# A change to a kernel

A Trainium2 kernel in raw Bass for eight cores. Each change is traced through the code before it is run; then its result is given, and at the end why.

## The inputs

From the reference program:

~~~python
kernel_name = 'mk_seq_preln_d1_jaxref_1024_ed2715'
def setup_inputs(seed: int = 0):
    np.random.seed(seed)
    _w = jnp.asarray
    def _L0_attn_setup():
        import jax, jax.numpy as jnp
        import numpy as np
        B, S, E, H = (2, 2048, 1024, 16)
        D = E // H
        key = jax.random.key(seed)
        ks = jax.random.split(key, 8)
        hidden_states = jax.random.normal(ks[0], (B, S, E), dtype=jnp.float32)
        Wq = jax.random.normal(ks[1], (E, E), dtype=jnp.float32) * 0.02
        Wk = jax.random.normal(ks[2], (E, E), dtype=jnp.float32) * 0.02
        Wv = jax.random.normal(ks[3], (E, E), dtype=jnp.float32) * 0.02
        bq = jnp.zeros((E,), jnp.float32)
        bk = jnp.zeros((E,), jnp.float32)
        bv = jnp.zeros((E,), jnp.float32)
        eye = jnp.eye(E, dtype=jnp.float32)
        Wfq = eye + jax.random.normal(ks[4], (E, E), dtype=jnp.float32) * 0.02
        Wfk = eye + jax.random.normal(ks[5], (E, E), dtype=jnp.float32) * 0.02
        bfq = jnp.zeros((E,), jnp.float32)
        bfk = jnp.zeros((E,), jnp.float32)
        return dict(hidden_states=hidden_states, Wq=Wq, bq=bq, Wk=Wk, bk=bk, Wv=Wv, bv=bv, Wfq=Wfq, bfq=bfq, Wfk=Wfk, bfk=bfk)
    _L0_attn_in = _L0_attn_setup()
    def _L0_ffn_setup():
        import jax, jax.numpy as jnp
        import numpy as np
        HIDDEN = 1024
        INNER = 4096
        def _weight_quant(w):
            scale = 1.0 / jnp.clip(jnp.mean(jnp.abs(w)), 1e-05)
            wq = jnp.clip(jnp.round(w * scale), -1.0, 1.0) / scale
            return w + jax.lax.stop_gradient(wq - w)
        def _act_quant(x):
            scale = 127.0 / jnp.clip(jnp.max(jnp.abs(x), axis=-1, keepdims=True), 1e-05)
            xq = jnp.clip(jnp.round(x * scale), -128.0, 127.0) / scale
            return x + jax.lax.stop_gradient(xq - x)
        def _bitlinear(x, w):
            return jnp.einsum('bsi,oi->bso', _act_quant(x), _weight_quant(w))
        key = jax.random.key(seed)
        k0, k1, k2, k3 = jax.random.split(key, 4)
        x = jax.random.normal(k0, (4, 2048, HIDDEN), dtype=jnp.float32)
        w_gate = jax.random.normal(k1, (INNER, HIDDEN), dtype=jnp.float32) / np.sqrt(HIDDEN)
        w_up = jax.random.normal(k2, (INNER, HIDDEN), dtype=jnp.float32) / np.sqrt(HIDDEN)
        w_down = jax.random.normal(k3, (HIDDEN, INNER), dtype=jnp.float32) / np.sqrt(INNER)
        return {'x': x, 'w_gate': w_gate, 'w_up': w_up, 'w_down': w_down}
    _L0_ffn_in = _L0_ffn_setup()
    _d = {
        "L0_attn_hidden_states": _L0_attn_in["hidden_states"],
        "L0_attn_Wq": _L0_attn_in["Wq"],
        "L0_attn_bq": _L0_attn_in["bq"],
        "L0_attn_Wk": _L0_attn_in["Wk"],
        "L0_attn_bk": _L0_attn_in["bk"],
        "L0_attn_Wv": _L0_attn_in["Wv"],
        "L0_attn_bv": _L0_attn_in["bv"],
        "L0_attn_Wfq": _L0_attn_in["Wfq"],
        "L0_attn_bfq": _L0_attn_in["bfq"],
        "L0_attn_Wfk": _L0_attn_in["Wfk"],
        "L0_attn_bfk": _L0_attn_in["bfk"],
        "L0_ffn_w_gate": _L0_ffn_in["w_gate"],
        "L0_ffn_w_up": _L0_ffn_in["w_up"],
        "L0_ffn_w_down": _L0_ffn_in["w_down"],
    }
    _x0 = _d["L0_attn_hidden_states"]
    _d["L0_attn_hidden_states"] = jax.random.normal(jax.random.fold_in(jax.random.key(seed), 1), (4, 4096, 1024), dtype=_x0.dtype)
    del _x0
    return _d
~~~

## The kernel

This version passes the check below. Parts that the changes do not touch are left out, as marked.

~~~python
import numpy as np
import ml_dtypes
import concourse.bass as bass
import concourse.mybir as mybir
from concourse.bass_utils import run_bass_kernel_spmd
from contextlib import ExitStack
F32 = mybir.dt.float32
F16 = mybir.dt.float16
BF16 = mybir.dt.bfloat16
I32 = mybir.dt.int32
F8 = mybir.dt.float8e4
AX = mybir.AxisListType.X
ALU = mybir.AluOpType
ACTF = mybir.ActivationFunctionType
bfd = ml_dtypes.bfloat16
D = 1024
CH = D // 128
DI = 4096
NPAIR = 8
PSTR = 130
EPS = 1e-5
TQ = 16
TKV = 32
NQ = TQ * 128
ROUND32 = 12582912.0
ROUND16 = 1536.0
DEFER = 5
NE = 8
NWST = 4
NWF = 3
NP1 = 0
NTAIL = 4
NRET = 3
NPRE = 3
LAG = 3
AD = 5
FD = 4
NXF = 6
class Queue:
    def __init__(self, e, sems):
        self.e, self.sems, self.met, self.held, self.n = e, sems, {}, None, 0
    def wait_ge(self, name, value):
        if value <= self.met.get(name, 0):
            return
        self.met[name] = value
        if self.held:
            self.e.wait_ge(*self.held)
        self.held = (self.sems[name], value)
    def put(self, inst, done=None, by=1):
        if self.held:
            inst.wait_op(self.held[0], self.held[1], "sem-ge")
            self.held = None
        if done:
            inst.then_inc(self.sems[done], by)
        return inst
    def tick(self, inst, own):
        self.put(inst, own)
        self.n += 1
        return self.n
    def after(self, own, n):
        self.wait_ge(own, n)
SEMS = """
# ... lines 63 to 72 left out
def build_nc():
    nc = bass.Bass("TRN2", target_bir_lowering=False,
                   dynamic_dma_scratch_size=1024)
    def ext(name, shape, dt=F32):
        return nc.dram_tensor(name, shape, dt, kind="ExternalInput")
# ... lines 78 to 84 left out
    y_out = nc.dram_tensor("y", [NQ, D], F32, kind="ExternalOutput")
    s_eq = nc.dram_tensor("s_eq", [TQ * D, 128], BF16, kind="Internal")
    s_aq = nc.dram_tensor("s_aq", [TQ * D, 128], BF16, kind="Internal")
    s_hq = nc.dram_tensor("s_hq", [TQ * DI, 128], BF16, kind="Internal")
    top = [1152]
    def region(size):
        top[0] += size
        assert top[0] <= 229344, top[0]
        return top[0] - size
    def sb(name, n, dt, off):
        return nc.alloc_sbuf_tensor_at(name, [128, n], dt, offset=off)
# ... lines 96 to 130 left out
    wcq = sb("wcq", CH * D, BF16, rWC)
# ... lines 132 to 146 left out
    NEQ = len(eqs)
    def eq_buf(t):
        return xT_of(TQ + t) if t > TQ - DEFER else eqs[t % NEQ]
# ... lines 150 to 164 left out
    kvs = sb("kvs", NPAIR * PSTR, BF16, rKV)
# ... lines 166 to 171 left out
    def hqT_at(t, c):
        if t % 3 < 2:
            b = (hqTa, hqTb)[t % 3]
        else:
            b, c = (hqTc, hqTd)[c // 16], c % 16
        return b, c * 128
    def turn(t):
        return t - 1 if t > 1 else 0
    def xf(t, a=0, b=D):
        if t == 1:
            return xone[:, a:b]
        s = turn(t) % NXF
        r = xr if s < 4 else xr2
        s = s % 4
        return r[:, s * D + a:s * D + b]
    def xh_of(i):
        return xhs[i % 2 if i < NE else 0]
    def xT_of(i):
        return xTs[i if i < NE else (i - NE) % 5]
    def vraw(i):
        return vra[:, i * D:(i + 1) * D] if i < 4 else vrb[i - 4][...]
    st = ExitStack()
    ps = st.enter_context(nc.psum_tensor("ps", [128, 4096], F32))
    S = {n: st.enter_context(nc.semaphore(n)) for n in SEMS}
    AB = [ps[:, 0:1024], ps[:, 1024:2048], ps[:, 3072:4096]]
    G = [ps[:, 0:512], ps[:, 512:1024]]
    U = [ps[:, 1024:1536], ps[:, 1536:2048]]
    T = ps[:, 2048:2560]
    Tb, Th = T.bitcast(BF16), T.bitcast(F16)
    KB = [ps[:, 2560:3072], ps[:, 3072:3584], ps[:, 3584:4096]]
    def bank4(i):
        return ps[:, 1024 * i:1024 * i + 512].bitcast(BF16)
    wnat3 = wnat[...].rearrange("p (j d) -> p j d", d=D)
    def rows(name, j, dst):
        return (name, j, w_in[name].ap()[j * 128:(j + 1) * 128, :],
                lambda s: s, dst[:, j * D:(j + 1) * D])
    def block(b, h):
        return ("wk", 2 * b + h,
                w_in["wk"].ap()[h * 512:(h + 1) * 512,
                                b * 256:(b + 1) * 256]
                .rearrange("(j p) c -> p j c", p=128),
                lambda s: s.rearrange("p (j c) -> p j c", c=256),
                wnat3[:, 4 * h:4 * h + 4, b * 256:(b + 1) * 256])
# ... lines 215 to 219 left out
    NC = len(pieces)
    NV = 24
    piece_no = {(c[0], c[1]): n for n, c in enumerate(pieces)}
    EARLY = (NV, NV + 1, NV + 2, NV + 4)
    def slot_of(n):
        return stage[:, (n % 8) * D:(n % 8 + 1) * D]
    def on_dve(n):
        return n >= 8 and (n % 2 == 0 if n < NV else n % 4 != 3)
    def cast_by(n):
        if n >= NV and n % 4 == 1:
            return "castp"
        return "castv" if on_dve(n) else "casta"
# ... lines 232 to 235 left out
    def cast_of(name, j):
        return cast_at[piece_no[name, j]]
    WI = [wg_in, wu_in, wd_in]
    def unit_src(w, u):
        if w < 2:
            c, h = u // 2, u % 2
            return WI[w].ap()[c * 128:(c + 1) * 128, h * 2048:(h + 1) * 2048]
        return wd_in.ap()[u * 256:(u + 1) * 256, :].rearrange(
            "(c p) i -> p c i", p=128)
    def unit_dst(w, u):
        return (wg8, wu8, wd8)[w][:, u * 2048:(u + 1) * 2048]
# ... lines 247 to 254 left out
    NA = len(units)
    units += [(1, 2, u) for u in range(NP1, 16)] + [(2, 2, u) for u in range(16)]
    unit_no = {k: n for n, k in enumerate(units)}
    NU = len(units)
    cq_slot = {5 + m: m for m in range(9)}
    slot_q = {i: i - TQ for i in range(TQ, TKV - DEFER)}
    late_q = list(range(TQ - DEFER, TQ))
# ... lines 262 to 291 left out
    for n, s in enumerate(wslot_of):
        if s is None:
            loaded[n] = (f"dR{units[n][1]}{units[n][2]}", 16)
        else:
            same = [m for m in range(n) if wslot_of[m] == s]
            prev_in_slot[n] = same[-1] if same else None
            loaded[n] = (f"dW{s}", 16 * len(same) + 16)
    last_x = max(m for m in range(NU) if wslot_of[m] == NWST - 1)
    last_w = max(unit_no[2, w, u] for w in range(2) for u in range(16))
    scaled = {n: sum(1 for m in range(n + 1) if units[m][0] == 2)
              for n in range(NU)}
    order_of_scale = {1: 1, 0: 2, 2: 3}
    def wslot(n):
        s = wslot_of[n]
        if s is None:
            k = units[n][2] - 16 + NRET
            return keep[units[n][1]][:, k * 2048:(k + 1) * 2048]
        return wst[:, s * 2048:(s + 1) * 2048]
    def start_unit(q, n):
        p_, w, u = units[n]
        dst = wslot(n)
        if w == 2:
            dst = dst.rearrange("p (c i) -> p c i", i=D)
        if wslot_of[n] is None:
            if w == 0:
                q.wait_ge("BK", 2)
            else:
                q.wait_ge(*cast_at[NC - 1])
                q.wait_ge(*cast_at[NC - 2])
                q.wait_ge(*cast_at[NC - 3])
        elif prev_in_slot[n] is not None:
            q.wait_ge("unit", prev_in_slot[n] + 1)
        q.put(q.e.dma_start(dst, unit_src(w, u)), loaded[n][0], 16)
    seq = [("V", i) for i in range(4, NE)] + [("CK", m) for m in range(CH)]
    seq += ["BK", ("K", 0), ("K", 1)]
    for i in range(TKV):
# ... lines 328 to 333 left out
        if i == TKV - 1:
            seq.append(("Q", late_q[0]))
        elif i:
            seq.append(("K", i + 1))
    seq.append(("Q", late_q[1]))
    seq.append(("Q", late_q[2]))
    bank_of = {k: n % 2 for n, k in enumerate(seq)}
    bank_of["Q", late_q[3]], bank_of["Q", late_q[4]] = 0, 2
    def raw_done(i):
        return ("VRv", 1) if i == 2 else ("VRa", i + 1 if i < 2 else i)
    def cke_done(m):
        return ("CKv" if m % 2 == 0 else "CKa", m // 2 + 1)
    def store_eq(q, t):
        q.put(q.e.dma_start(
            s_eq.ap()[t * D:(t + 1) * D, :].rearrange("(c n) k -> n c k", n=128),
            eq_buf(t)[...].rearrange("p (c k) -> p c k", k=128)),
            eqs_done(t)[0], 16)
    def x_done(i):
        return f"dX{i % 4}", 16 * (i // 4 + 1)
    def x2in_done(t):
        if t == 1:
            return "dXone", 16
        s, k = turn(t) % NXF, turn(t) // NXF
        return ((f"dX{s}", 16 * (8 + k + 1)) if s < 4 else
                (f"dF{s}", 16 * (k + 1)))
    def y_done(t):
        if t == 1:
            return "dYone", 16
        return f"dY{turn(t) % NXF}", 16 * (turn(t) // NXF + 1)
    def eqs_done(t):
        return f"dE{t % NEQ}", 16 * (t // NEQ + 1)
    def aq_done(t):
        return f"dB{t % 2}", 16 * ((t - AD) // 2 + 1)
    def eld_done(t):
        return f"dL{t % 2}", 16 * (t // 2 + 1)
    def ctx_bank(t, part):
        return KB[part] if t <= FD + 1 else (KB[0], T, KB[0])[part]
    def downs(t):
        return () if t < FD else range(FD - LAG + 1) if t == FD else (t - LAG,)
    lg1 = lg[:, D:2 * D]
    lq_at = {t: lg1 for t in range(TQ - DEFER + 1)}
# ... lines 375 to 378 left out
    def xsrc(i):
        t, src = (i, x_oth) if i < TQ else (i - TQ, x_own)
        return src.ap()[t * 128:(t + 1) * 128, :]
    def tensor(e):
        pe = Queue(e, S)
        free = [raw_done(0), raw_done(1), ("cm", 3)]
        t_free = [raw_done(2)]
        def product(key, lhs, rhs, freed, row=None):
            b = bank_of[key]
            pe.wait_ge(*free[b])
            free[b] = freed
            for h in range(2):
                if h == 1 and row:
                    xt(row)
                for c in range(CH):
                    pe.put(e.matmul(AB[b][:, 512 * h:512 * h + 512], lhs(c),
                                    rhs[:, c * D + 512 * h:c * D + 512 * h + 512],
                                    start=(c == 0), stop=(c == CH - 1)),
                           key[0] if h == 1 and c == CH - 1 else None)
        def x_lhs(i):
            x = xT_of(i)
            return lambda c: x[:, c * 128:c * 128 + 128]
        def col_lhs(m):
            return lambda c: wnat[:, c * D + m * 128:c * D + m * 128 + 128]
        def bias_sum(k, b):
            pe.wait_ge("bsum", CH * (k + 1))
            pe.wait_ge(*free[b])
            for h in range(2):
                pe.put(e.matmul(AB[b][:, 512 * h:512 * h + 512], ones[...],
                                bacc[:, 512 * h:512 * h + 512], start=True,
                                stop=True), "BK" if h else None)
        def transposes(i, out):
            pe.wait_ge("XH", i + 1)
            pe.wait_ge("ids", 16)
            for c in range(CH):
                pe.put(e.transpose(out[:, c * 128:(c + 1) * 128],
                                   xh_of(i)[:, c * 128:(c + 1) * 128], identb[...]),
                       "XT" if c == CH - 1 else None)
        def v4(i, j):
            pe.wait_ge("XTe", i + 1)
            pe.wait_ge(*cast_of("wvT", j))
            for h in range(2):
                pe.put(e.matmul(
                    ps[:, 1024 * i + 512 * h:1024 * i + 512 * h + 512],
                    xT_of(i)[:, j * 128:j * 128 + 128],
                    wv[:, j * D + 512 * h:j * D + 512 * h + 512],
                    start=(j == 0), stop=(j == CH - 1)),
                    "V" if h == 1 and j == CH - 1 else None)
        def xt(i):
            pe.wait_ge(*t_free[0])
            transposes(i, Tb)
            t_free[0] = ("XTe", i + 1)
        def kv(i):
            s = i % 2
            pe.wait_ge("VRv", 1)
            pe.wait_ge(*raw_done(3))
            pe.wait_ge("VC", i + 1)
            for pr in range(NPAIR):
                pe.put(e.matmul(
                    KB[pr // 3][:, PSTR * (pr % 3):PSTR * (pr % 3) + 129],
                    ek[:, s * D + pr * 128:s * D + pr * 128 + 128],
                    vst[:, s * 1040 + pr * PSTR:s * 1040 + pr * PSTR + 129],
                    start=(i == 0 and pr % 3 == 0),
                    stop=(i == TKV - 1 and pr in (2, 5, 7))),
                    "KV" if pr == NPAIR - 1 else None)
        def k_(i):
            pe.wait_ge("XTe", i + 1)
            pe.wait_ge(*cke_done(7))
            pe.wait_ge(*cke_done(6))
            product(("K", i), x_lhs(i), wck, ("TK", i + 1))
        def v_(i, row=None):
            pe.wait_ge("XTe", i + 1)
            product(("V", i), x_lhs(i), wv,
                    raw_done(i) if i < NE else ("VC", i + 1), row)
        def q_(t):
            pe.wait_ge("CQe", 8)
            product(("Q", t), x_lhs(TQ + t), wcq, ("TQ", t + 1))
        def mean(w):
            pe.wait_ge("msum", order_of_scale[w])
            pe.wait_ge(*t_free[0])
            pe.put(e.matmul(T[:, 0:1], ones[...], msum[:, w:w + 1], start=True,
                            stop=True), "MN")
            t_free[0] = ("mean", order_of_scale[w])
        x_in = [9.9, 12.9, 16.3, 21.1]
        w_in_at = [9.8, 11.4, 14.6, 16.2, 19.4, 21.0, 22.6, 24.2]
        order4 = [(x_in[i] - 1.4, i, -1) for i in range(4)]
        order4 += [(max(x_in[i], w_in_at[j]), i, j) for i in range(4)
                   for j in range(CH)]
        for _, i, j in sorted(order4):
            if j < 0:
                transposes(i, bank4(i))
            elif j < 6:
                v4(i, j)
        for i in (2, 0, 1, 3):
            v4(i, 6)
        v4(2, 7)
        v4(0, 7)
        v4(1, 7)
        xt(4)
        v4(3, 7)
        for i in range(4, NE):
            v_(i, i + 1 if i + 1 < NE else None)
        for m in range(CH):
            for j in (7, 6):
                pe.wait_ge(*cast_of("wfkT", j))
            for j in (2 * (m // 2), 2 * (m // 2) + 1):
                pe.wait_ge(*cast_of("wk", j))
            product(("CK", m), col_lhs(m), wfT, cke_done(m))
        bias_sum(0, bank_of["BK"])
        free[bank_of["BK"]] = ("BKe", 1)
        k_(0)
        k_(1)
        for i in range(TKV):
# ... lines 492 to 497 left out
            if i in cq_slot:
                m = cq_slot[i]
                if m < 8:
                    pe.wait_ge(*cast_of("wq", 7))
                    pe.wait_ge(*cast_of("wfqT", 7))
                    pe.wait_ge(*cast_of("wfqT", 6))
                    product(("CQ", m), col_lhs(m), wfT, ("CQe", m + 1))
                else:
                    bias_sum(1, bank_of["CQ", m])
# ... lines 507 to 509 left out
            if i == TKV - 1:
                q_(late_q[0])
            elif i:
                k_(i + 1)
            if i >= NE:
                kv(i)
            elif i:
                kv(i - 1)
            if NE <= i + 2 < TKV:
                xt(i + 2)
        q_(late_q[1])
        def ctx(t, part, bank):
            prs = range(3 * part, min(3 * part + 3, NPAIR))
            pe.wait_ge("kvsv", 1)
            pe.wait_ge("kvsa", 1)
            pe.wait_ge(*eld_done(t))
            for k, pr in enumerate(prs):
                pe.put(e.matmul(
                    bank[:, PSTR * k:PSTR * k + PSTR],
                    eld[t % 2][:, pr * 128:pr * 128 + 128],
                    kvs[:, pr * PSTR:pr * PSTR + PSTR],
                    start=(k == 0), stop=(pr in (2, 5, 7))),
                    "ctx" if pr in (2, 5, 7) else None)
        def aq_transposes(t):
            pe.wait_ge(*t_free[0])
            pe.wait_ge("idh", 16)
            pe.wait_ge("aq16", t + 1)
            for c in range(CH):
                pe.put(e.transpose(Th[:, c * 128:(c + 1) * 128],
                                   aq16[:, c * 128:(c + 1) * 128], identh[...]),
                       "AT" if c == CH - 1 else None)
            t_free[0] = ("aqT", t + 1)
        def down(t, h):
            if t:
                pe.wait_ge("y", 2 * (t - 1) + h + 1)
            else:
                pe.wait_ge("cm", 3 * (FD + 1) + 2 + h)
            for c in range(32):
                b, o = hqT_at(t, c)
                pe.wait_ge(f"dG{c // 16}{t % 3}", 16 * (t // 3 + 1))
                pe.wait_ge("unit", unit_no[2, 2, c // 2] + 1)
                pe.put(e.matmul(
                    KB[1 + h], b[:, o:o + 128],
                    wd8[:, c * D + 512 * h:c * D + 512 * h + 512],
                    start=(c == 0), stop=(c == 31)),
                    "down" if c == 31 else None)
        def half(t, oc, out, w8, done):
            a = aqT[:, (t % 2) * D:(t % 2 + 1) * D]
            for c in range(CH):
                pe.put(e.matmul(
                    out, a[:, c * 128:c * 128 + 128],
                    w8[:, c * DI + 512 * oc:c * DI + 512 * oc + 512],
                    start=(c == 0), stop=(c == CH - 1)),
                    done if c == CH - 1 else None)
        for p in range(3):
            ctx(0, p, KB[p])
        q_(late_q[2])
        q_(late_q[3])
        q_(late_q[4])
        aq_transposes(0)
        ctx(1, 0, KB[0])
        for t in range(TQ):
            if 0 < t <= FD:
                pe.wait_ge("cm", 3 * t + 3)
                for k in range(3):
                    ctx(t + 1, k, KB[k])
            for oc in range(8):
                b = oc % 2
                k = 8 * t + oc
                if k < 2:
                    pe.wait_ge("TQ", late_q[3] + 1)
                else:
                    pe.wait_ge("silu", k - 1)
                if t < AD:
                    pe.wait_ge("aqT", t + 1)
                else:
                    pe.wait_ge(*aq_done(t))
                pe.wait_ge("unit", last_w + 1)
                half(t, oc, G[b], wg8, "G")
                if t + 1 < AD and oc == 7:
                    aq_transposes(t + 1)
                if k < 2:
                    pe.wait_ge("TQ", late_q[2] + 1)
                else:
                    pe.wait_ge("h", k - 1)
                half(t, oc, U[b], wu8, "U")
                if t == 2 and oc == 0:
                    mean(2)
                if oc == 0 and (t == 0 or FD < t < TQ - 1):
                    if t == 0:
                        pe.wait_ge("TQ", late_q[4] + 1)
                        ctx(t + 1, 1, KB[1])
                        ctx(t + 1, 2, KB[2])
                    else:
                        pe.wait_ge("cm", 3 * t + 3)
                        ctx(t + 1, 0, KB[0])
                        pe.wait_ge(*t_free[0])
                        ctx(t + 1, 1, T)
                        t_free[0] = ("cm", 3 * (t + 1) + 2)
                if FD < t < TQ - 1 and oc == 1:
                    pe.wait_ge("cm", 3 * (t + 1) + 1)
                    ctx(t + 1, 2, KB[0])
            for d in downs(t):
                down(d, 0)
# ... lines 614 to 617 left out
    def sync(e):
        sp = Queue(e, S)
        def load(sem, out, in_):
            sp.put(e.dma_start(out, in_), sem, 16)
        def load_x(i):
            if i >= 4:
                sp.wait_ge("XH", i - 3)
            load(x_done(i)[0], xr[:, (i % 4) * D:(i % 4 + 1) * D], xsrc(i))
        def load_bias(n, dst):
            load(n, dst[...], b_in[n].ap().rearrange("(a d) -> a d", a=1)
                 .broadcast_to([128, D]))
        def load_piece(n):
            if n >= 8:
                sp.wait_ge(*cast_at[n - 8])
            load(f"dS{n % 8}", pieces[n][3](slot_of(n)), pieces[n][2])
# ... lines 633 to 655 left out
        def load_xf(t):
            k = turn(t)
            if t == 1:
                sp.wait_ge(*eqs_done(2 * NEQ - 3))
                sp.wait_ge(*eqs_done(2 * NEQ - 2))
            elif k < 4:
                sp.wait_ge("XH", TKV - 3 + k)
            elif k < NXF:
                sp.wait_ge("unit", last_x + 1)
            else:
                sp.wait_ge(*y_done(t - NXF if t > NXF + 1 else 0))
            load(x2in_done(t)[0], xf(t), xsrc(TQ + t))
        for i in range(TKV):
# ... lines 669 to 677 left out
            if 4 <= i < TKV - 4:
                load_x(i + 4)
            elif i >= TKV - 4:
                load_xf(i + 4 - TKV)
            for n in slot_units[i]:
                if n > 4 and wslot_of[n] is not None:
                    start_unit(sp, n)
        def load_eld(t):
            if t >= 2:
                sp.wait_ge("ctx", 3 * (t - 2) + 3)
            elif t == 1:
                sp.wait_ge("KV", TKV)
            sp.wait_ge(*eqs_done(t))
            sp.put(e.dma_start(eld[t % 2][...],
                               s_eq.ap()[t * D:(t + 1) * D, :], transpose=True),
                   eld_done(t)[0], 16)
        def store_y(t):
            sp.wait_ge("y", 2 * t + 2)
            sp.put(e.dma_start(y_out.ap()[t * 128:(t + 1) * 128, :], xf(t)),
                   y_done(t)[0], 16)
        def aq_move(t):
# ... lines 699 to 707 left out
            sp.put(e.dma_start(aqT[:, s * D:(s + 1) * D],
                               s_aq.ap()[t * D:(t + 1) * D, :], transpose=True),
                   aq_done(t)[0], 16)
        def hq_rows(t, h):
            o = t * DI + 2048 * h
            return s_hq.ap()[o:o + 2048, :]
        def hq_out(t):
            for h in range(2):
                sp.wait_ge("hq", 4 * t + 2 * h + 2)
                sp.put(e.dma_start(
                    hq_rows(t, h).rearrange("(c n) k -> n c k", n=128),
                    hqs[:, 2048 * h:2048 * h + 2048].rearrange(
                        "p (c k) -> p c k", k=128)), f"dH{h}", 16)
        def hq_back(t):
            for h in range(2):
                if t >= 3:
                    sp.wait_ge("down", 2 * (t - 3) + 2)
                if t == 2 and h == 0:
                    sp.wait_ge(*y_done(1))
                sp.wait_ge("Q", TQ)
                sp.wait_ge("EQ", TQ - 1)
                for k in range(NEQ):
                    sp.wait_ge(*eqs_done(TQ - 1 - k))
                sp.wait_ge(f"dH{h}", 16 * (t + 1))
                b, o = hqT_at(t, 16 * h)
                sp.put(e.dma_start(b[:, o:o + 2048], hq_rows(t, h),
                                   transpose=True), f"dG{h}{t % 3}", 16)
        load_eld(0)
        for n in range(NA, NA + NWF):
            start_unit(sp, n)
        load_eld(1)
        load_xf(4)
        load_xf(5)
        for t in range(TQ):
            if t + 2 < TQ:
                load_eld(t + 2)
            if t == 0:
                for k in late_q[1:]:
                    sp.wait_ge("EQ", k + 1)
                    store_eq(sp, k)
            if t == FD:
                hq_back(1)
            if t:
                hq_out(t - 1)
            if t == FD - 1:
                hq_back(0)
            for d in downs(t - 1):
                store_y(d)
            if t == 2:
                load_xf(NXF)
            if NXF < t + 2 < TQ:
                load_xf(t + 2)
            if t == FD + 1:
                hq_back(2)
            if t > FD:
                hq_back(t - 2)
            if AD <= t + 1 < TQ:
                aq_move(t + 1)
        hq_back(TQ - 2)
        hq_out(TQ - 1)
        hq_back(TQ - 1)
        for t in range(TQ - 1 - LAG, TQ):
            store_y(t)
# ... lines 771 to 773 left out
    def vector(e):
        v = Queue(e, S)
        def cast(n):
            name, j, _, view, out = pieces[n]
            v.wait_ge(f"dS{n % 8}", 16 * (n // 8 + 1))
            if n >= NV:
                v.wait_ge("BK", 1)
            v.put(e.tensor_copy(out, view(slot_of(n))), "castv")
        def stats(i):
            s = i % 4
            v.wait_ge(*x_done(i))
            for h in range(2):
                k = v.tick(e.bn_stats(
                    bnst[:, s * 12 + 6 * h:s * 12 + 6 * h + 6],
                    xr[:, s * D + 512 * h:s * D + 512 * h + 512]), "dve")
            v.after("dve", k)
            v.put(e.bn_aggr(mv[:, 2 * s:2 * s + 2],
                            bnst[:, s * 12:s * 12 + 12]), "mv")
        def x_hat(i):
            s = i % 4
            v.wait_ge("r", i + 1)
            if i >= NE:
                v.wait_ge("XT", i)
            elif i >= 2:
                v.wait_ge("XT", i - 1)
            v.put(e.tensor_scalar(
                xh_of(i)[...], xr[:, s * D:(s + 1) * D], mv[:, 2 * s:2 * s + 1],
                rr[:, s:s + 1], op0=ALU.subtract, op1=ALU.mult), "XH")
        def xt_out(i):
            v.wait_ge("XT", i + 1)
            v.put(e.tensor_copy(xT_of(i)[...], bank4(i) if i < 4 else Tb), "XTe")
        def tk(i):
            v.wait_ge("K", i + 1)
            v.wait_ge("BKe", 1)
            if i:
                v.wait_ge("EK", i)
            v.put(e.tensor_tensor(lg[:, 0:D], AB[bank_of["K", i]], bkc[...],
                                  op=ALU.add), "TK")
            v.wait_ge("TK", i + 1)
            v.put(e.reduce_max(nm[:, i % 2:i % 2 + 1], lg[:, 0:D], axis=AX,
                               negate=True), "MK")
        def tq(t):
            v.wait_ge("Q", t + 1)
            v.wait_ge("CQe", 9)
            if 0 < t <= TQ - DEFER:
                v.wait_ge("EQ", t)
            elif t == late_q[1]:
                v.wait_ge("EK", TKV)
            elif t == late_q[3]:
                v.wait_ge("EQ", late_q[0] + 1)
            v.put(e.tensor_tensor(lq_at[t], AB[bank_of["Q", t]], bqc[...],
                                  op=ALU.add), "TQ")
        def mq(t):
            v.wait_ge("TQ", t + 1)
            if t >= 6:
                v.wait_ge("EQ", t - 5)
            v.put(e.reduce_max(nm[:, 2 + t % 6:3 + t % 6], lq_at[t], axis=AX,
                               negate=True), "MQ")
        def cke(m):
            v.wait_ge("CK", m + 1)
            v.put(e.tensor_copy(wck[:, m * D:(m + 1) * D],
                                AB[bank_of["CK", m]]), "CKv")
        def cqe(m):
            b = AB[bank_of["CQ", m]]
            if m < 8:
                v.wait_ge("CQ", m + 1)
                v.wait_ge("VE", m // 2 + 1)
                v.put(e.tensor_copy(wcq[:, m * D:(m + 1) * D], b), "CQe")
            else:
                v.wait_ge("BK", 2)
                v.wait_ge("bfq", 16)
                v.put(e.tensor_tensor(bqc[...], bqc[...], b, op=ALU.add), "CQe")
        def mean1(w):
            v.wait_ge("unit", unit_no[1, w, 15] + 1)
            v.put(e.reduce_sum(msum[:, w:w + 1], absc[:, 16 * w:16 * w + 16],
                               axis=AX), "msum")
        def mean2(w):
            v.wait_ge("MN", order_of_scale[w])
            v.put(e.tensor_scalar(
                msum[:, 12 + w:13 + w], T[:, 0:1], 1.0 / (D * DI), EPS,
                op0=ALU.mult, op1=ALU.max), "mean")
            v.wait_ge("mean", order_of_scale[w])
            v.put(e.reciprocal(msum[:, 4 + w:5 + w], msum[:, 12 + w:13 + w]),
                  "scale")
            v.put(e.tensor_scalar(
                msum[:, 8 + w:9 + w], msum[:, 12 + w:13 + w],
                1.0 / 127.0 if w < 2 else 1.0, None, op0=ALU.mult), "deq")
# ... lines 861 to 873 left out
        def rz_(i):
            v.wait_ge("EK", i + 1)
            v.put(e.reciprocal(rz[:, i % 2:i % 2 + 1], zk[:, i % 2:i % 2 + 1]),
                  "rz")
        v.put(e.memset(ones[...], 1.0), "memset")
        v.put(e.memset(cst[:, 0:1], EPS), "memset")
        v.put(e.memset(cst[:, 1:2], -ROUND32), "memset")
        v.put(e.memset(kvs[...], 0.0), "memset")
        stats(0)
        x_hat(0)
# ... lines 884 to 960 left out
        pv = KB[0][:, 0:3 * PSTR].rearrange("p (c k) -> p c k", k=PSTR)
        kv = kvs[:, 0:3 * PSTR].rearrange("p (c k) -> p c k", k=PSTR)
        for h in range(2):
            p0 = 64 * h
# ... lines 965 to 969 left out
        mq(late_q[0])
        tq(late_q[1])
        def ctx(t, part, bank):
            npr = 3 if part < 2 else 2
            r = rden[:, 6 * part:6 * part + 2 * npr]
            pv = bank[:, 0:npr * PSTR].rearrange("p (c k) -> p c k", k=PSTR)
            o = tmp[:, 384 * part:384 * part + npr * 128]
            x2 = xf(t, 384 * part, 384 * part + npr * 128)
            n = 3 * t + part + 1
            v.wait_ge("ctx", n)
            v.put(e.reciprocal(r.rearrange("p (c k) -> p c k", k=2),
                               pv[:, :, 128:130]), "rden")
            v.wait_ge("rden", n)
            v.put(e.tensor_tensor(
                o.rearrange("p (c h k) -> p c h k", h=2, k=64),
                pv[:, :, 0:128].rearrange("p c (h k) -> p c h k", k=64),
                r.rearrange("p (c h k) -> p c h k", h=2, k=1)
                .broadcast_to([128, npr, 2, 64]), op=ALU.mult), "cm")
            v.wait_ge("cm", n)
            v.wait_ge("xb", t + 1)
            v.put(e.tensor_tensor(x2, x2, o, op=ALU.add), "x2")
        def ln2a(t):
            x2 = xf(t)
            v.wait_ge("x2", 3 * t + 3)
            for h in range(2):
                k = v.tick(e.bn_stats(bn2[:, 6 * h:6 * h + 6],
                                      x2[:, 512 * h:512 * h + 512]), "dve")
            v.after("dve", k)
            v.put(e.bn_aggr(mv2[...], bn2[...]), "mv2")
            v.wait_ge("mv2", t + 1)
            if t:
                v.wait_ge("aq16", t)
            v.put(e.tensor_scalar(tmp[...], x2, mv2[:, 0:1], None,
                                  op0=ALU.subtract), "xc")
# ... lines 1004 to 1028 left out
        def ln2c(t):
            s = 8 * (t % 2)
            v.wait_ge("xc", t + 1)
            k = v.tick(e.tensor_reduce(l2[:, s + 1:s + 2], tmp[...], axis=AX,
                                       op=ALU.max, apply_absolute_value=True),
                       "dve")
            v.after("dve", k)
            if t:
                v.wait_ge("r2", t)
            else:
                v.wait_ge("r2a", 1)
            v.put(e.tensor_scalar(
                l2[:, s + 2:s + 3], l2[:, s + 1:s + 2], l2[:, s:s + 1], EPS,
                op0=ALU.mult, op1=ALU.max), "mxr")
            v.wait_ge("mxr", t + 1)
            k = v.tick(e.reciprocal(l2[:, s + 3:s + 4], l2[:, s + 2:s + 3]),
                       "dve")
            v.after("dve", k)
            v.put(e.tensor_scalar(
                l2[:, s + 4:s + 5], l2[:, s + 3:s + 4], l2[:, s:s + 1], 127.0,
                op0=ALU.mult, op1=ALU.mult), "f2")
            v.wait_ge("deq", 2)
            for k in range(2):
                v.put(e.tensor_scalar(
                    l2[:, s + 5 + k:s + 6 + k], l2[:, s + 2:s + 3],
                    msum[:, 8 + k:9 + k], None, op0=ALU.mult), "sgu")
        def aqt(t):
            s = t % 2
            v.wait_ge("AT", t + 1)
            v.put(e.tensor_scalar(aqT[:, s * D:(s + 1) * D], Th, -ROUND16, None,
                                  op0=ALU.add), "aqT")
        def aq_row(t):
            v.wait_ge("aq16", t + 1)
            v.put(e.tensor_scalar(aq16[...].bitcast(BF16), aq16[...], -ROUND16,
                                  None, op0=ALU.add), "aqb")
        for p in range(3):
            ctx(0, p, KB[p])
        ln2a(0)
        ln2c(0)
        tq(late_q[2])
        tq(late_q[3])
        mq(late_q[1])
        aqt(0)
        mq(late_q[2])
        tq(late_q[4])
        mq(late_q[3])
        mq(late_q[4])
        def y_(t, h):
            x2 = xf(t, 512 * h, 512 * h + 512)
            d = 8 * (t % 8)
            if h == 0:
                v.wait_ge("hc", t + 1)
                v.wait_ge("deq", 3)
                k = v.tick(e.tensor_scalar(
                    hsc[:, d + 3:d + 4], hsc[:, d + 1:d + 2], msum[:, 10:11],
                    None, op0=ALU.mult), "dve")
                v.after("dve", k)
            v.wait_ge("down", 2 * t + h + 1)
            v.put(e.scalar_tensor_tensor(
                x2, KB[1 + h], hsc[:, d + 3:d + 4], x2, op0=ALU.mult,
                op1=ALU.add), "y")
        def h_(t, oc):
# ... lines 1091 to 1095 left out
            if t:
                v.wait_ge("hq", 4 * (t - 1) + k + 1)
            elif k > 1:
                v.wait_ge("EQ", late_q[2 * k - 2] + 1)
            v.put(e.scalar_tensor_tensor(
# ... lines 1101 to 1103 left out
            if oc % 2:
                v.wait_ge("h", n)
                v.put(e.tensor_reduce(
                    hmx[:, s2 + k:s2 + k + 1], hmid[:, D * k:D * k + D],
                    axis=AX, op=ALU.max, apply_absolute_value=True), "hmx")
        def h_scale(t):
            s, s2 = 8 * (t % 8), 4 * (t % 2)
            v.wait_ge("hmx", 4 * t + 4)
            k = v.tick(e.tensor_reduce(hsc[:, s:s + 1], hmx[:, s2:s2 + 4],
                                       axis=AX, op=ALU.max), "dve")
            v.after("dve", k)
            v.put(e.tensor_scalar(hsc[:, s + 1:s + 2], hsc[:, s:s + 1], EPS,
                                  1.0 / 127.0, op0=ALU.max, op1=ALU.mult), "hc")
            v.wait_ge("hc", t + 1)
            v.put(e.reciprocal(hsc[:, s + 2:s + 3], hsc[:, s + 1:s + 2]), "hs")
        for t in range(TQ):
            if 0 < t <= FD:
                for k in range(3):
                    ctx(t + 1, k, ctx_bank(t + 1, k))
            for oc in range(8):
# ... lines 1124 to 1126 left out
                if t + 1 < TQ:
                    if oc == 0 and not 0 < t <= FD:
                        ctx(t + 1, 0, ctx_bank(t + 1, 0))
                        ctx(t + 1, 1, ctx_bank(t + 1, 1))
                    if oc == 1 and not 0 < t <= FD:
                        ctx(t + 1, 2, ctx_bank(t + 1, 2))
                    if oc == 2:
# ... lines 1134 to 1138 left out
                    if oc == 6 and t + 1 < AD:
                        aqt(t + 1)
                    elif oc == 6:
                        aq_row(t + 1)
            h_scale(t)
# ... lines 1144 to 1151 left out
    def scalar(e):
        a = Queue(e, S)
        last_junk = [0]
        def rstd(i):
            s = i % 4
            a.wait_ge("memset", 4)
            a.wait_ge("mv", i + 1)
            k = a.tick(e.activation(lnv[:, s:s + 1], mv[:, 2 * s + 1:2 * s + 2],
                                    ACTF.Ln, bias=cst[:, 0:1], scale=1.0), "act")
            a.after("act", k)
            a.put(e.activation(rr[:, s:s + 1], lnv[:, s:s + 1], ACTF.Exp,
                               bias=0.0, scale=-0.5), "r")
        def cast(n):
            name, j, _, view, out = pieces[n]
            a.wait_ge(f"dS{n % 8}", 16 * (n // 8 + 1))
            if n >= NV:
                a.wait_ge("BK", 1)
            a.put(e.activation(out, view(slot_of(n)), ACTF.Copy, bias=0.0,
                               scale=1.0), "casta")
        def v_raw(i):
            b = (ps[:, 1024 * i:1024 * i + 1024] if i < 4 else
                 AB[bank_of["V", i]])
            a.wait_ge("V", i + 2 if i < 2 else i + 1)
            a.put(e.activation(vraw(i), b, ACTF.Copy, bias=0.0, scale=1.0),
                  "VRa")
        def cke(m):
            a.wait_ge("CK", m + 1)
            a.put(e.activation(wck[:, m * D:(m + 1) * D], AB[bank_of["CK", m]],
                               ACTF.Copy, bias=0.0, scale=1.0), "CKa")
# ... lines 1181 to 1239 left out
        def ek_(i):
            a.wait_ge("MK", i + 1)
            if i >= 2:
                a.wait_ge("KV", i - 1)
            a.put(e.activation(
                ek[:, (i % 2) * D:(i % 2 + 1) * D], lg[:, 0:D], ACTF.Exp,
                bias=nm[:, i % 2:i % 2 + 1], scale=1.0,
                accum_out=zk[:, i % 2:i % 2 + 1]), "EK")
        def ve(i):
            s = i % 2
            b = vraw(i) if i < NE else AB[bank_of["V", i]]
            o = vst[:, s * 1040:(s + 1) * 1040].rearrange(
                "p (c k) -> p c k", k=PSTR)
            if i < NE:
                a.wait_ge(*raw_done(i))
            else:
                a.wait_ge("V", i + 1)
            if i >= 2:
                a.wait_ge("KV", i - 1)
            a.wait_ge("rz", i + 1)
            a.put(e.activation(
                o[:, :, 0:128], b.rearrange("p (c k) -> p c k", k=128),
                ACTF.Copy, bias=0.0, scale=rz[:, s:s + 1]), "VE")
            a.put(e.activation(
                o[:, :, 128:129],
                rz[:, s:s + 1].rearrange("p (c k) -> p c k", c=1)
                .broadcast_to([128, NPAIR, 1]), ACTF.Copy, bias=0.0,
                scale=1.0), "VC")
# ... lines 1268 to 1276 left out
                bias=nm[:, 2 + t % 6:3 + t % 6], scale=1.0), "EQ")
            if t <= TQ - DEFER:
                a.wait_ge("EQ", t + 1)
                store_eq(a, t)
        def tail_unit(k):
            unit(NA + k)
            start_unit(a, NA + k + NWF)
        ek_(0)
        ve(0)
        ek_(1)
        for i in range(TKV):
            us = slot_units[i]
            if i:
                ve(i)
            for w in (1, 0):
                if i == (14, 7)[w]:
                    for u in kept:
                        start_unit(a, unit_no[1, w, u])
            if i < 4:
                for n in range(NV + 4 * i, NV + 4 * i + 4):
                    if cast_by(n) == "casta":
                        cast(n)
            for n in us[0:1]:
                unit(n)
            if NE <= i + 3 < TKV:
                rstd(i + 3)
            if i in slot_q:
                eq_(slot_q[i])
            for n in us[1:2]:
                unit(n)
            if 0 < i < TKV - 1:
# ... lines 1308 to 1313 left out
        for b in (1, 2):
            npr = 3 if b < 2 else 2
            pv = KB[b][:, 0:npr * PSTR].rearrange("p (c k) -> p c k", k=PSTR)
            kv = kvs[:, 3 * b * PSTR:(3 * b + npr) * PSTR].rearrange(
                "p (c k) -> p c k", k=PSTR)
            for h in range(2):
# ... lines 1320 to 1336 left out
        def aq(t):
            s = 8 * (t % 2)
            a.wait_ge("f2", t + 1)
            if t > AD:
                a.wait_ge("dA", 16 * (t - AD))
            elif t:
                a.wait_ge("AT", t)
            a.put(e.activation(aq16[...], tmp[...], ACTF.Copy, bias=ROUND16,
                               scale=l2[:, s + 4:s + 5]), "aq16")
# ... lines 1346 to 1349 left out
        def silu_(t, oc):
            s, n = 8 * (t % 2), 8 * t + oc + 1
            a.wait_ge("sgu", 2 * t + 1)
            if n > 2:
                a.wait_ge("h", n - 2)
            elif n == 2:
                a.wait_ge(*eqs_done(late_q[0]))
            else:
# ... lines 1358 to 1362 left out
        def hq_(t, g):
            if t:
                a.wait_ge(f"dH{g // 2}", 16 * t)
            else:
                a.wait_ge("EQ", TQ - 1)
            a.wait_ge("hr", 4 * t + g + 1)
            a.put(e.activation(
                hqs[:, g * D:(g + 1) * D], hmid[:, g * D:(g + 1) * D],
                ACTF.Copy, bias=-ROUND32, scale=1.0), "hq")
        for t in range(TQ):
            us = ffn_units.get(t, {})
            for oc in range(8):
                if 0 < t <= FD and oc < 2:
                    hq_(t - 1, 2 * oc)
                    silu_(t, oc)
# ... lines 1378 to 1382 left out
                if oc in us:
                    unit(us[oc])
                    if us[oc] + NWF < NU:
                        start_unit(a, us[oc] + NWF)
            if t >= FD:
                for g in range(4):
                    hq_(t, g)
    def gpsimd(e):
        g = Queue(e, S)
        def unit(n):
            p_, w, u = units[n]
            if p_ == 1:
                return
            b = wslot(n)
            if wslot_of[n] is None:
                g.wait_ge("unit", unit_no[1, w, u] + 1)
            else:
                g.wait_ge(*loaded[n])
            g.wait_ge("scale", order_of_scale[w])
            g.put(e.tensor_scalar(b, b, msum[:, 4 + w:5 + w], ROUND32,
                                  op0=ALU.mult, op1=ALU.add), "usc")
        def x_bias(t):
            g.wait_ge("bv", 16)
            g.wait_ge(*x2in_done(t))
            g.put(e.tensor_tensor(xf(t), xf(t), bvb[...], op=ALU.add), "xb")
        def h_round(t, k):
            o = hmid[:, k * D:(k + 1) * D]
            s = 8 * (t % 8) + 2
            g.wait_ge("hs", t + 1)
            g.put(e.tensor_scalar(o, o, hsc[:, s:s + 1], ROUND32, op0=ALU.mult,
                                  op1=ALU.add), "hr")
        def cast(n):
            name, j, _, view, out = pieces[n]
            g.wait_ge(f"dS{n % 8}", 16 * (n // 8 + 1))
            g.wait_ge("BK", 1)
            g.put(e.tensor_copy(out, view(slot_of(n))), "castp")
# ... lines 1419 to 1444 left out
def _layouts(inputs):
    def f32(n):
        return np.asarray(inputs[n], np.float32)
    hs = f32("L0_attn_hidden_states")
    B, S, _ = hs.shape
# ... lines 1450 to 1475 left out
def kernel(**inputs):
    nc = build_nc()
    res = run_bass_kernel_spmd(nc, _layouts(inputs), core_ids=list(range(8)))
    B, S, E = inputs["L0_attn_hidden_states"].shape
    out = np.empty((B, S, E), np.float32)
    half = S // 2
    for c in range(2 * B):
        b, h = c // 2, c % 2
        out[b, h * half:(h + 1) * half] = res.results[c]["y"]
    return out
~~~

## The check

Each version is built for the chip and then run in the instruction-level simulator with its race detector on. The run must end, and the outputs must be finite and agree with the reference within bounds. A version can fail by a data race, a semaphore race, a deadlock, NaN or inf, wrong values, a read of memory that it has not written, or a refusal by the build. The simulator fills memory that was never written with NaN and refuses most reads of bytes that still belong to an earlier tile. The race detector takes semaphore waits and drains, with what follows from them, as order. Queue order serves between TensorE's matmuls and transposes, except in the row-tile case below; on another engine it does not order a compute instruction's write after an earlier compute instruction's read, whatever the distance. It also counts as data races, when nothing orders them, two engines on one PSUM bank and 32-partition quadrant, reads included; two matmuls from different row tiles of one tiling mode into one bank and quadrant; and two Pool instructions in which different Q7 cores both read or both write the same 16 partitions, the cores being counted from each operand's start partition. A wait on an engine's compute instruction covers its earlier compute instructions. Most reads of SBUF or PSUM bytes last written under another tensor's name are refused, padding included.

## Change 1, to the kernel above

~~~diff
--- before.py
+++ after.py
@@ -348,6 +348,8 @@
             s_eq.ap()[t * D:(t + 1) * D, :].rearrange("(c n) k -> n c k", n=128),
             eq_buf(t)[...].rearrange("p (c k) -> p c k", k=128)),
             eqs_done(t)[0], 16)
+    def back_done(t, h):
+        return f"dG{h}{t % 3}", 16 * (t // 3 + (4 if t % 3 < 2 else 1))
     def x_done(i):
         return f"dX{i % 4}", 16 * (i // 4 + 1)
     def x2in_done(t):
@@ -424,6 +426,11 @@
                     wv[:, j * D + 512 * h:j * D + 512 * h + 512],
                     start=(j == 0), stop=(j == CH - 1)),
                     "V" if h == 1 and j == CH - 1 else None)
+        def warm(n):
+            pe.wait_ge("memset", 4)
+            for _ in range(n):
+                pe.put(e.matmul(KB[2], kvs[:, 0:128], kvs[:, 0:512],
+                                start=True, stop=True))
         def xt(i):
             pe.wait_ge(*t_free[0])
             transposes(i, Tb)
@@ -459,18 +466,23 @@
             pe.put(e.matmul(T[:, 0:1], ones[...], msum[:, w:w + 1], start=True,
                             stop=True), "MN")
             t_free[0] = ("mean", order_of_scale[w])
-        x_in = [9.9, 12.9, 16.3, 21.1]
-        w_in_at = [9.8, 11.4, 14.6, 16.2, 19.4, 21.0, 22.6, 24.2]
-        order4 = [(x_in[i] - 1.4, i, -1) for i in range(4)]
-        order4 += [(max(x_in[i], w_in_at[j]), i, j) for i in range(4)
-                   for j in range(CH)]
-        for _, i, j in sorted(order4):
-            if j < 0:
-                transposes(i, bank4(i))
-            elif j < 6:
+        warm(12)
+        transposes(0, bank4(0))
+        warm(8)
+        v4(0, 0)
+        transposes(1, bank4(1))
+        for i, j in ((0, 1), (1, 0), (1, 1), (0, 2), (1, 2)):
+            v4(i, j)
+        transposes(2, bank4(2))
+        for i, j in ((0, 3), (1, 3), (2, 0), (2, 1), (2, 2), (2, 3),
+                     (0, 4), (1, 4), (2, 4)):
+            v4(i, j)
+        transposes(3, bank4(3))
+        for j in range(5):
+            v4(3, j)
+        for j in (5, 6):
+            for i in (2, 0, 1, 3):
                 v4(i, j)
-        for i in (2, 0, 1, 3):
-            v4(i, 6)
         v4(2, 7)
         v4(0, 7)
         v4(1, 7)
@@ -546,7 +558,7 @@
                 pe.wait_ge("cm", 3 * (FD + 1) + 2 + h)
             for c in range(32):
                 b, o = hqT_at(t, c)
-                pe.wait_ge(f"dG{c // 16}{t % 3}", 16 * (t // 3 + 1))
+                pe.wait_ge(*back_done(t, c // 16))
                 pe.wait_ge("unit", unit_no[2, 2, c // 2] + 1)
                 pe.put(e.matmul(
                     KB[1 + h], b[:, o:o + 128],
@@ -730,8 +742,15 @@
                     sp.wait_ge(*eqs_done(TQ - 1 - k))
                 sp.wait_ge(f"dH{h}", 16 * (t + 1))
                 b, o = hqT_at(t, 16 * h)
-                sp.put(e.dma_start(b[:, o:o + 2048], hq_rows(t, h),
-                                   transpose=True), f"dG{h}{t % 3}", 16)
+                n = 4 if t < 2 else 1
+                r = 2048 // n
+                for k in range(n):
+                    if t < 2:
+                        sp.wait_ge("G", 8 * (t + FD - 1) + 3 * h + k + 1)
+                    sp.put(e.dma_start(
+                        b[:, o + r * k:o + r * k + r],
+                        hq_rows(t, h)[r * k:r * k + r, :], transpose=True),
+                        back_done(t, h)[0], 16)
         load_eld(0)
         for n in range(NA, NA + NWF):
             start_unit(sp, n)
@@ -745,12 +764,10 @@
                 for k in late_q[1:]:
                     sp.wait_ge("EQ", k + 1)
                     store_eq(sp, k)
-            if t == FD:
-                hq_back(1)
             if t:
                 hq_out(t - 1)
-            if t == FD - 1:
-                hq_back(0)
+            if FD - 1 <= t <= FD:
+                hq_back(t - FD + 1)
             for d in downs(t - 1):
                 store_y(d)
             if t == 2:
@@ -1065,10 +1082,10 @@
             ctx(0, p, KB[p])
         ln2a(0)
         ln2c(0)
+        tq(late_q[3])
+        aqt(0)
         tq(late_q[2])
-        tq(late_q[3])
         mq(late_q[1])
-        aqt(0)
         mq(late_q[2])
         tq(late_q[4])
         mq(late_q[3])
@@ -1289,7 +1306,7 @@
             if i:
                 ve(i)
             for w in (1, 0):
-                if i == (14, 7)[w]:
+                if i == (14, 4)[w]:
                     for u in kept:
                         start_unit(a, unit_no[1, w, u])
             if i < 4:
~~~

### Trace

1. Hunks in diff order.
 - `back_done(t, h)`: new value formula on semaphores `dG{h}{t%3}`.
 - `warm(n)`: PE matmuls into `KB[2]` (columns 3584:4096, bank 7) reading `kvs`, after `memset` 4.
 - The start-up PE order (`order4`) becomes a fixed list with `warm(12)` and `warm(8)`.
 - `down` waits on `back_done`.
 - `hq_back` for t<2 becomes four transposes per half, each behind a `G` wait.
 - In the SP loop, `hq_back(1)` moves after `hq_out(3)`.
 - Vector: `tq(late_q[3])`, `aqt(0)`, `tq(late_q[2])` replace `tq(late_q[2])`, `tq(late_q[3])`; `mq(late_q[1])` now follows `aqt(0)`.
 - Scalar: the kept-unit loads for w=1 move from i=7 to i=4.

2. `back_done` counts.
 - t=0: four DMAs of 16 give 64, and the formula gives 16*(0+4)=64.
 - t=3 adds one: 80 = 16*(1+4). t=1 gives 64, t=4 gives 80. t=2 gives 16.
 - Could 64 be met early by another transfer? `hq_back(3)` waits `down` 2, and `down(0)` waits 64 first. Every share of the four must land for 64, which is the full-count condition the Trainium skill states in its DMA page. This closes.

3. Slices of the split transposes.
 - n=4, r=512: source `hq_rows(t, h)[r*k:r*k+r, :]`, destination columns `o+512k`. Row c*128+n of the source becomes column c*128+n, so the four quarters equal the old single transpose.
 - For t>=2, n=1 and r=2048 as before. All are issued from SP, so there is a single transpose stream.

4. Do the `G` waits hang?
 - t=0: values 8*3+3h+k+1, that is 25..28 and 28..31, within PE tile 3 (25..32). SP stands at loop t=3, having issued `load_eld(5)` and `hq_out(2)`.
 - PE tile 3 needs `eld(4)`, loaded at SP t=2, and `h` and `silu` progress. `h_` needs `hq` for tile 2, and `hq_(2, g)` needs `dH` 32 from `hq_out(1)` at SP t=2. Nothing comes from SP after this point.
 - t=1: 33..36 and 36..39, tile 4. `hq_(3, g)` needs `dH` 48 from `hq_out(2)`, already issued. PE issues all eight `G` halves before `down(0)` and `down(1)`. `aq_move(5)` is needed only at tile 5. No cycle.
 - `hq_out(3)` now precedes `hq_back(1)`, and waits `hq` 14 and 16, produced by scalar in tile 4 without any `dG`.

5. `warm`. Who writes `kvs` first? `v.put(e.memset(kvs[...], 0.0), "memset")` is the fourth memset, and `memset` 4 covers it; the vector engine issues it before any wait on PE. The slices 0:128 and 0:512 lie in 1040 columns. The output is 512 fp32, one bank. Bank 7 is next written by `v4(3, 0)` with start, on PE itself, and no other engine touches it before then. Later writes to `kvs` come after `KV`. Legal and ordered.

6. New start-up order.
 - Per i, j runs 0..7 ascending: i=0: 0; 1; 2; 3; 4; 5,6; 7. i=3: 0..4; 5,6; 7. The starts and stops hold.
 - `XT` order is still 0,1,2,3, and the `V` order is still 2,0,1,3.
 - `v4(i, 0)` overwrites `bank4(i)` behind `XTe` i+1. The intermediate `v4` calls signal nothing, so moving `(0,1)` after `transposes(1)` and the j=5 products after `v4(3, 4)` can starve nobody.

7. Kept loads at i=4. `(14, 7)[w]` indexes w=1 to 7, now 4, so the loads concerned wait on `cast_at` of the last three pieces, not `BK` 2. Scalar's own casts end at i=3. The vector and Pool placement of the rest is left out, as is `eq_`. The printed waits protect the staging bytes, and no cycle is shown.

8. The `tq` swap, with late_q = 11..15. `TQ` is a count. Before these calls `tq(12)` gives 13. The old order gave `tq(13)`→14, `tq(14)`→15. The new order gives `tq(14)`→14, `tq(13)`→15, then `tq(15)`→16.

9. PE users of `TQ`. G for k<2 waits `late_q[3] + 1` = 15, now after both. U waits 14, which alone would name `tq(14)` only. Is the bank of Q13 still being read? `half(0, 0, G[0], ...)` stands earlier on PE behind 15, so both reads are finished. `KB[1]` and `KB[2]` wait 16. These close.

10. Does `aqt(0)` before `tq(13)` hang? It waits `AT` 1 from `aq_transposes(0)`, behind `q_(15)`. `q_(14)` waits for its bank's earlier reader, `q_(13)` for an earlier one, and `q_(15)` for `cm` 3; none needs `tq(13)`. `aq16` 1 comes from scalar's `aq(0)` after `f2`. Whether scalar runs `eq_(12)`, needing `mq(12)`, before `aq(0)` is in left-out lines; no claim is made.

11. Vector users of `TQ`: `mq(t)` has `v.wait_ge("TQ", t + 1)` and reads `lq_at[t]`.
 - `mq(12)` waits 13: `tq(12)`, fine.
 - `mq(13)` waits 14. That value is now reached by `tq(14)`. The write of `lq_at[13]` is `tq(13)`, whose increment makes 15.
 - Does another wait cover it? On the vector queue after `tq(13)` stand `mq(12)` (TQ 13, EQ 7) and `mq(13)` (TQ 14, EQ 8). The EQ values belong to early tiles and were raised before `tq(13)`. No wait on TQ 15 stands before `mq(14)`.
 - Does queue order serve? Both instructions are on VectorE, and the check grants queue order between TensorE instructions. The Trainium skill's VectorE page says the pipeline drain does not make a same-engine read-after-write safe without a semaphore; it also reports that one intervening DVE operation removed the stale read on the chip, and `mq(12)` is such an operation. The printed waits nevertheless give no order between the write and the read.

12. Weighing. The split transposes, the semaphore counts, the warm-up and the reordered start-up close on printed lines. The swap leaves `reduce_max` of `lq_at[13]` unordered after `tensor_tensor` into the same bytes: the numbered wait of `mq(13)` is met by the other tile. That happens on every schedule, so a data race on SBUF is the forecast. The remaining doubts are whether the intervening `mq(12)` suffices for the detector, and the unseen scalar order.

Verdict before the run: it fails with a data race (chance of passing: 20 in 100).

### Result

The version failed with a data race.

~~~text
RaceCondition: Single-core race (core 0)
READ(hmid_79) without proper synchronization with prior op WRITE(hmid_79) which is DVE instruction #366, but this READ is only synchronized with DVE instructions through #364.
Prior Instruction I-5943 : DVE TensorTensor out=[dt.float32@hmid_79_set+2048:[[4096, 128], [1, 1024]]] in=[dt.float32@ps_set+1024:[[4096, 128], [1, 1024]], dt.float32@bqc_112_set:[[1024, 128], [1, 1024]]] op=AluOpType.add  update:S[TQ]++1
Current Instruction I-5945 : DVE TensorReduce wait:S[TQ]>=14 out=[dt.float32@nm_53_set+3:[[8, 128], [1, 1]]] in=[dt.float32@hmid_79_set+2048:[[4096, 128], [1, 1024]]] op=AluOpType.max axis=AxisListType.X negate=True  update:S[MQ]++1
~~~

## Trying a fix

Step 11 found it: I-5943 (#366) is `tq(13)` writing `hmid` at 2048, I-5945 is `mq(13)`, whose TQ>=14 orders only through #364, `tq(14)`. `mq(13)` must wait for 15. The U wait names 14 for the same bank; step 9's earlier 15 masks that.

~~~diff
--- before.py
+++ after.py
@@ -602,5 +602,5 @@
                     aq_transposes(t + 1)
                 if k < 2:
-                    pe.wait_ge("TQ", late_q[2] + 1)
+                    pe.wait_ge("TQ", late_q[3] + 1)
                 else:
                     pe.wait_ge("h", k - 1)
@@ -842,5 +842,5 @@
                                   op=ALU.add), "TQ")
         def mq(t):
-            v.wait_ge("TQ", t + 1)
+            v.wait_ge("TQ", t + 2 if t == late_q[2] else t + 1)
             if t >= 6:
                 v.wait_ge("EQ", t - 5)
~~~

`mq(13)` now waits for 15, the increment of `tq(13)`, which stands two instructions earlier, so it cannot hang. `mq(14)` needs 14 and is covered by 15. The U wait becomes 15, already met by the G wait. No count or byte moves. The vector engine had reached `mq(13)`, so `aqt(0)` was not starved. What remains is the split transposes and their `dG` counts, which the first fault may hide, though their arithmetic closes. Chance of passing: 88 in 100.

The patched version passed the check.

The pass confirms that `mq(13)` needed the 15, and that the split transposes and their `dG` counts close in the simulator; the patched version was not run on a chip. The patch cures the fault and keeps the change. The U edit adds no wait, since 15 is already met, so no run proves it. The G wait still names 15 where `tq(14)` makes 14, which is more than its bank needs; it also covers the U bank. `q_` also still records `t + 1`, but no later product waits on what `q_(13)` and `q_(14)` record.

## Why change 1 failed

The deciding rule comes from the check and the message: on the vector queue a semaphore wait orders a read after a write, and queue order does not. Before the change the `tq` calls ran in rising t, so the count `t + 1` in `mq(t)` was the increment of its own write.

On a chip it is unclear: the Trainium skill's VectorE page says the drain does not make such a read safe, yet one intervening DVE op removed the stale read it measured. One instruction, `mq(12)`, stands between them here. Not run.

The trace in hindsight. Step 11 decided it, on the counts of step 8, and those counts hold.

The result settles the first doubt of step 12: the intervening `mq(12)` does not satisfy the detector. The patched version keeps the `tq` order, so step 10's doubt about the left-out scalar order is settled in the simulator as well; steps 7 and 10 rested partly on left-out lines. The trace named no second fault, and the pass showed none.

To carry over. When calls that share one counting semaphore are reordered, recompute the count at which each call's own increment lands, and check every wait on that semaphore against them, same-engine readers included.
